# Split semaphore waits with loop-dependent thresholds across the token, state, router and expert phases

A Trainium2 kernel in raw Bass, reviewed for correctness before it was run.

## The reference

~~~python
import numpy as np
import jax
import jax.numpy as jnp
def _softmax(x, axis=-1):
    return jax.nn.softmax(x, axis=axis)
def _gelu(x):
    return jax.nn.gelu(x, approximate=True)
def _silu(x):
    return jax.nn.silu(x)
def _sigmoid(x):
    return jax.nn.sigmoid(x)
def _layernorm(x, axis=-1, eps=1e-05):
    m = jnp.mean(x, axis=axis, keepdims=True)
    v = jnp.var(x, axis=axis, keepdims=True)
    return (x - m) / jnp.sqrt(v + eps)
def _scatter_add(tgt, idx, src, axis=0):
    return tgt.at[idx].add(src)
def _segment_sum(src, seg, n):
    return jax.ops.segment_sum(src, seg, n)
kernel_name = 'mk_audio_tower_d1_tok_audfeat1024_r4_acee5c'
def setup_inputs(seed: int=0):
    np.random.seed(seed)
    _w = jnp.asarray
    def _rec_inputs():
        import jax
        import jax.numpy as jnp
        _rk = jax.random.key(seed)
        x = -0.000125008 + 0.999885 * jax.random.normal(jax.random.fold_in(_rk, 1), (128, 125, 256), jnp.float32)
        return x
    x = _rec_inputs()
    def _L0_tok_setup():
        import jax, jax.numpy as jnp
        import numpy as np
        H = 32
        DECAY = 0.9
        key = jax.random.key(seed)
        ks = jax.random.split(key, 6)
        B, T, D = (8, 1024, 256)
        x = jax.random.normal(ks[0], (B, T, D), dtype=jnp.float32)
        s = 1.0 / np.sqrt(D)
        Wv = jax.random.normal(ks[1], (D, D), dtype=jnp.float32) * s
        bv = jax.random.normal(ks[2], (D,), dtype=jnp.float32) * s
        Wo = jax.random.normal(ks[3], (D, D), dtype=jnp.float32) * s
        bo = jax.random.normal(ks[4], (D,), dtype=jnp.float32) * s
        w = jnp.asarray(DECAY ** np.arange(H), dtype=jnp.float32)
        decay_w = w / jnp.sum(w)
        return {'x': x, 'Wv': Wv, 'bv': bv, 'Wo': Wo, 'bo': bo, 'decay_w': decay_w}
    _L0_tok_all = _L0_tok_setup()
    _L0_tok_in = {k: v for k, v in _L0_tok_all.items() if k in ('Wv', 'bv', 'Wo', 'bo', 'decay_w')}
    del _L0_tok_all
    def _L0_attn_setup():
        import jax, jax.numpy as jnp
        import numpy as np
        import math
        H = 256
        NHALF = 32
        B = 4
        L = 1024
        DT_MIN, DT_MAX = (0.001, 0.1)
        def _kernel(log_dt, log_A_real, A_imag, C, L_len):
            dt = jnp.exp(log_dt)
            A = -jnp.exp(log_A_real) + 1j * A_imag
            Cc = C[..., 0] + 1j * C[..., 1]
            dtA = A * dt[:, None]
            Cw = Cc * (jnp.exp(dtA) - 1.0) / A
            l = jnp.arange(L_len)
            vand = jnp.exp(dtA[..., None] * l)
            K = 2.0 * jnp.einsum('hn,hnl->hl', Cw, vand).real
            return K
        key = jax.random.key(seed)
        k_x, k_dt, k_c, k_d = jax.random.split(key, 4)
        x = jax.random.normal(k_x, (B, L, H), dtype=jnp.float32)
        log_dt = jax.random.uniform(k_dt, (H,), dtype=jnp.float32) * (math.log(DT_MAX) - math.log(DT_MIN)) + math.log(DT_MIN)
        log_A_real = jnp.log(0.5 * jnp.ones((H, NHALF), dtype=jnp.float32))
        A_imag = math.pi * jnp.broadcast_to(jnp.arange(NHALF, dtype=jnp.float32), (H, NHALF))
        C = jax.random.normal(k_c, (H, NHALF, 2), dtype=jnp.float32) / math.sqrt(NHALF)
        D = jax.random.normal(k_d, (H,), dtype=jnp.float32)
        return {'x': x, 'log_dt': log_dt, 'log_A_real': log_A_real, 'A_imag': A_imag, 'C': C, 'D': D}
    _L0_attn_all = _L0_attn_setup()
    _L0_attn_in = {k: v for k, v in _L0_attn_all.items() if k in ('log_dt', 'log_A_real', 'A_imag', 'C', 'D')}
    del _L0_attn_all
    def _L0_ffn_setup():
        import jax, jax.numpy as jnp
        import numpy as np
        N_EMBD = 256
        N_EXPERTS = 8
        TOP_K = 2
        CAPACITY_FACTOR = 1.25
        key = jax.random.key(seed)
        ks = jax.random.split(key, 8)
        B, T, C, E, H = (8, 512, N_EMBD, N_EXPERTS, 4 * N_EMBD)
        w = lambda k, shape: jax.random.normal(k, shape, jnp.float32) * 0.02
        return {'x': jax.random.normal(ks[0], (B, T, C), jnp.float32), 'rW1': w(ks[1], (C, H)), 'rb1': jnp.zeros((H,), jnp.float32), 'rW2': w(ks[2], (H, H)), 'rb2': jnp.zeros((H,), jnp.float32), 'rW3': w(ks[3], (H, E)), 'rb3': jnp.zeros((E,), jnp.float32), 'eW1': w(ks[4], (E, C, H)), 'eb1': jnp.zeros((E, H), jnp.float32), 'eW2': w(ks[5], (E, H, C)), 'eb2': jnp.zeros((E, C), jnp.float32)}
    _L0_ffn_all = _L0_ffn_setup()
    _L0_ffn_in = {k: v for k, v in _L0_ffn_all.items() if k in ('rW1', 'rb1', 'rW2', 'rb2', 'rW3', 'rb3', 'eW1', 'eb1', 'eW2', 'eb2')}
    del _L0_ffn_all
    return {'x': x, 'L0_tok_Wv': _L0_tok_in['Wv'], 'L0_tok_bv': _L0_tok_in['bv'], 'L0_tok_Wo': _L0_tok_in['Wo'], 'L0_tok_bo': _L0_tok_in['bo'], 'L0_tok_decay_w': _L0_tok_in['decay_w'], 'L0_attn_log_dt': _L0_attn_in['log_dt'], 'L0_attn_log_A_real': _L0_attn_in['log_A_real'], 'L0_attn_A_imag': _L0_attn_in['A_imag'], 'L0_attn_C': _L0_attn_in['C'], 'L0_attn_D': _L0_attn_in['D'], 'L0_ffn_rW1': _L0_ffn_in['rW1'], 'L0_ffn_rb1': _L0_ffn_in['rb1'], 'L0_ffn_rW2': _L0_ffn_in['rW2'], 'L0_ffn_rb2': _L0_ffn_in['rb2'], 'L0_ffn_rW3': _L0_ffn_in['rW3'], 'L0_ffn_rb3': _L0_ffn_in['rb3'], 'L0_ffn_eW1': _L0_ffn_in['eW1'], 'L0_ffn_eb1': _L0_ffn_in['eb1'], 'L0_ffn_eW2': _L0_ffn_in['eW2'], 'L0_ffn_eb2': _L0_ffn_in['eb2']}
def reference(x, L0_tok_Wv, L0_tok_bv, L0_tok_Wo, L0_tok_bo, L0_tok_decay_w, L0_attn_log_dt, L0_attn_log_A_real, L0_attn_A_imag, L0_attn_C, L0_attn_D, L0_ffn_rW1, L0_ffn_rb1, L0_ffn_rW2, L0_ffn_rb2, L0_ffn_rW3, L0_ffn_rb3, L0_ffn_eW1, L0_ffn_eb1, L0_ffn_eW2, L0_ffn_eb2):
    import jax
    import jax.numpy as jnp
    def _L0_tok_ref(x, Wv, bv, Wo, bo, decay_w):
        import jax, jax.numpy as jnp
        import numpy as np
        H = 32
        DECAY = 0.9
        B, T, D = x.shape
        Hlen = decay_w.shape[0]
        x_pad = jnp.pad(x, ((0, 0), (Hlen, 0), (0, 0)))
        kernel = jnp.broadcast_to(decay_w[:, None, None], (Hlen, 1, D))
        s = jax.lax.conv_general_dilated(x_pad, kernel, window_strides=(1,), padding='VALID', dimension_numbers=('NWC', 'WIO', 'NWC'), feature_group_count=D)
        attended = s @ Wv.T + bv * jnp.sum(decay_w)
        return attended @ Wo.T + bo
    def _L0_attn_ref(x, log_dt, log_A_real, A_imag, C, D):
        import jax, jax.numpy as jnp
        import numpy as np
        import math
        H = 256
        NHALF = 32
        B = 4
        L = 1024
        DT_MIN, DT_MAX = (0.001, 0.1)
        def _kernel(log_dt, log_A_real, A_imag, C, L_len):
            dt = jnp.exp(log_dt)
            A = -jnp.exp(log_A_real) + 1j * A_imag
            Cc = C[..., 0] + 1j * C[..., 1]
            dtA = A * dt[:, None]
            Cw = Cc * (jnp.exp(dtA) - 1.0) / A
            l = jnp.arange(L_len)
            vand = jnp.exp(dtA[..., None] * l)
            K = 2.0 * jnp.einsum('hn,hnl->hl', Cw, vand).real
            return K
        xt = jnp.swapaxes(x, -1, -2)
        Lc = xt.shape[-1]
        K = _kernel(log_dt, log_A_real, A_imag, C, Lc)
        n = 2 * Lc
        Kf = jnp.fft.rfft(K.astype(jnp.float32), n=n)
        xf = jnp.fft.rfft(xt.astype(jnp.float32), n=n)
        y = jnp.fft.irfft(xf * Kf, n=n)[..., :Lc]
        y = y + xt * D[:, None]
        return jnp.swapaxes(y, -1, -2).astype(x.dtype)
    def _L0_ffn_ref(x, rW1, rb1, rW2, rb2, rW3, rb3, eW1, eb1, eW2, eb2):
        import jax, jax.numpy as jnp
        import numpy as np
        N_EMBD = 256
        N_EXPERTS = 8
        TOP_K = 2
        CAPACITY_FACTOR = 1.25
        B, T, C = x.shape
        E = rb3.shape[0]
        k = TOP_K
        capacity = int(T / E * CAPACITY_FACTOR)
        h = jax.nn.relu(x @ rW1 + rb1)
        h = jax.nn.relu(h @ rW2 + rb2)
        scales = jax.nn.softmax(h @ rW3 + rb3, axis=-1)
        topk_scales, topk_experts = jax.lax.top_k(scales, k)
        e_flat = topk_experts.reshape(B, T * k)
        onehot = jax.nn.one_hot(e_flat, E, dtype=jnp.int32)
        pos_excl = jnp.cumsum(onehot, axis=1) - onehot
        pos = jnp.take_along_axis(pos_excl, e_flat[..., None], axis=-1)[..., 0]
        keep = pos < capacity
        pos_c = jnp.where(keep, pos, capacity)
        b_idx = jnp.broadcast_to(jnp.arange(B)[:, None], (B, T * k))
        x_rep = jnp.repeat(x, k, axis=1)
        dispatched = jnp.zeros((E, B, capacity, C), x.dtype)
        dispatched = dispatched.at[e_flat, b_idx, pos_c].set(jnp.where(keep[..., None], x_rep, 0.0), mode='drop')
        hh = jax.nn.relu(jnp.einsum('ebnc,ech->ebnh', dispatched, eW1) + eb1[:, None, None, :])
        eout = jnp.einsum('ebnh,ehc->ebnc', hh, eW2) + eb2[:, None, None, :]
        gathered = eout[e_flat, b_idx, pos_c]
        gathered = jnp.where(keep[..., None], gathered, 0.0).reshape(B, T, k, C)
        out = jnp.sum(topk_scales[..., None] * gathered, axis=2)
        return out
    h = _L0_tok_ref(x, L0_tok_Wv, L0_tok_bv, L0_tok_Wo, L0_tok_bo, L0_tok_decay_w)
    h = h + _L0_attn_ref(_layernorm(h, axis=-1), L0_attn_log_dt, L0_attn_log_A_real, L0_attn_A_imag, L0_attn_C, L0_attn_D)
    h = h + _L0_ffn_ref(_layernorm(h, axis=-1), L0_ffn_rW1, L0_ffn_rb1, L0_ffn_rW2, L0_ffn_rb2, L0_ffn_rW3, L0_ffn_rb3, L0_ffn_eW1, L0_ffn_eb1, L0_ffn_eW2, L0_ffn_eb2)
    return h
_drawn_inputs = setup_inputs
def setup_inputs(seed=0):
    import zlib
    import numpy as np
    out = dict(_drawn_inputs(seed))
    spreads = {'L0_attn_log_A_real': (-0.6931471824645996, 0.6),
     'L0_ffn_rb1': (0.0, 0.601),
     'L0_ffn_rb2': (0.0, 0.441),
     'L0_ffn_rb3': (0.0, 0.49),
     'L0_ffn_eb1': (0.0, 0.8),
     'L0_ffn_eb2': (0.0, 0.703)}
    factors = {'L0_ffn_rW1': 3.397,
     'L0_ffn_rW2': 3.206,
     'L0_ffn_rW3': 3.06,
     'L0_ffn_eW1': 4.029,
     'L0_ffn_eW2': 3.139}
    for name, (base, spread) in spreads.items():
        noise = np.random.default_rng([zlib.crc32(name.encode()), seed]).standard_normal(out[name].shape)
        drawn = base * np.exp(spread * noise) if base else spread * noise
        out[name] = jnp.asarray(drawn.astype(out[name].dtype))
    for name, factor in factors.items():
        out[name] = (out[name] * factor).astype(out[name].dtype)
    return out
~~~

## The kernel before

This version passed the check below.

Parts that the change does not touch are left out, as marked.

~~~python
from contextlib import ExitStack
import concourse.bass as bass
from concourse import mybir
F32 = mybir.dt.float32
F32R = mybir.dt.float32r
BF16 = mybir.dt.bfloat16
I32 = mybir.dt.int32
ALU = mybir.AluOpType
ACT = mybir.ActivationFunctionType
AX = mybir.AxisListType.X
P = 128
B, TIN, C = 128, 125, 256
T = TIN + 1
TAPS = 32
NM = 32
CC = C // P
HID = 1024
HC = HID // P
E = 8
CAP = int(T / E * 1.25)
SL = E * CAP
HSL = SL // 2
EPS = 1e-5
GB = 4
NG = B // GB
GT = GB * T
PAIRS = B // 2
STEP = 4
TURNS = PAIRS // STEP
LPAD = 256
LOG2E = 1.4426950408889634
LN2_HI = 0.693145751953125
LN2_LO = 1.4286068203094172e-06
ROUND = 12582912.0
TWO_PI = 6.283185307179586
PI2_A = 6.28125
PI2_B = 0.0019350051879882812
PI2_C = 3.019915981956753e-07
PI_BELOW = 3.1415925
def wait(eng, sem, value):
    if isinstance(value, int) and value <= 0:
        return
    eng.wait_ge(sem, value)
class Chain:
    def __init__(self, eng, sem, base=0):
        self.eng, self.sem, self.base, self.n = eng, sem, base, 0
    def step(self, ins):
        ins.then_inc(self.sem, 1)
        self.n += 1
        self.eng.wait_ge(self.sem, self.base + self.n)
def split(chain, eng, hi, lo, src):
    chain.step(eng.tensor_copy(hi, src))
    chain.step(eng.tensor_tensor(lo, src, hi.bitcast(F32), ALU.subtract))
def matmul3(pe, out, w_hi, w_lo, x_hi, x_lo, start, stop):
    pe.matmul(out, w_hi, x_hi, start=start, stop=False)
    pe.matmul(out, w_hi, x_lo, start=False, stop=False)
# ... lines 57 to 76 left out
RSTD_STEPS = 2 + 4 * 4
def phase_tokens(nc, A, scratch, xn):
    h1_dram, kern_dram, taps_dram = scratch["h1"], scratch["kern"], scratch["taps"]
    with ExitStack() as ctx:
        def sb(name, shape, dt=F32):
            return ctx.enter_context(nc.sbuf_tensor(name, shape, dt))
        def sem(name):
            return ctx.enter_context(nc.semaphore(name))
# ... lines 85 to 122 left out
        NA, NB = 8, 16
# ... lines 124 to 130 left out
        AH = NA // 4
# ... lines 132 to 134 left out
        ps_s = [ctx.enter_context(nc.psum_tensor(f"ps_s{n}", [P, 512], F32)) for n in range(2)]
        ps_h = [ctx.enter_context(nc.psum_tensor(f"ps_h{n}", [P, 512], F32)) for n in range(2)]
        ps_w = [ctx.enter_context(nc.psum_tensor(f"ps_w{n}", [P, 512], F32)) for n in range(2)]
        ps_b = ctx.enter_context(nc.psum_tensor("ps_b", [P, 512], F32))
# ... lines 139 to 161 left out
        h1_ready = sem("h1_ready")
        stats_done = sem("stats_done")
        aggr_done = sem("aggr_done")
        rstd_chain = sem("rstd_chain")
        norm_ready = sem("norm_ready")
        norm_done = sem("norm_done")
        def load_x(sp, u, k):
# ... lines 169 to 205 left out
        def _(pool):
# ... lines 207 to 229 left out
            while m < NB:
                lo, mid = NB - 2 * m, NB - m
                if m == 1:
                    ch.step(pool.tensor_copy(vr[:, :, lo, :], zr[:]))
                    ch.step(pool.tensor_copy(vi[:, :, lo, :], zi[:]))
                else:
                    cmul(vr[:, :, lo:mid, :], vi[:, :, lo:mid, :], vr[:, :, mid:NB, :], vi[:, :, mid:NB, :],
                         wide(zr, m), wide(zi, m), q0[:, :, 0:m, :])
# ... lines 238 to 274 left out
        def _(act):
# ... lines 276 to 285 left out
            act.wait_ge(angles_ready, 1)
            act.activation(g["sin"][:], g["yi"][:], ACT.Sin).then_inc(sines_ready, 1)
            act.activation(g["cos"][:], g["t"][:], ACT.Sin).then_inc(sines_ready, 1)
            def turn(i, conv=True, norm=True):
                for k in range(STEP):
                    if conv:
                        u = i * STEP + k
                        act.wait_ge(conv_done, u + 1)
                        wait(act, proj_done, u - STEP + 1)
                        act.activation(s_hi[:, k], ps_s[k % 2][:, 0:2 * CC * T], ACT.Copy).then_inc(s_hi_ready, 1)
                    if norm:
                        v = (i - 2) * STEP + k
                        wait(act, norm_ready, i - 1)
                        for j in range(2):
                            n = 2 * k + j
                            act.activation(xn[:, bass.ds(2 * v + j, 1), :].rearrange("p o c -> p (o c)"), h1[:, k, j], ACT.Identity,
                                           bias=shift[:, n:n + 1], scale=rstd[:, n:n + 1]).then_inc(norm_done, 1)
            turn(0, norm=False)
            turn(1, norm=False)
            with act.Fori(2, TURNS) as i:
                turn(i)
            turn(TURNS, conv=False)
            turn(TURNS + 1, conv=False)
        @block.vector
        def _(dve):
# ... lines 311 to 372 left out
            def turn(i, conv=True, proj=True):
                for k in range(STEP):
# ... lines 375 to 378 left out
                                          ALU.subtract).then_inc(s_lo_ready, 1)
                    if proj:
                        v = (i - 1) * STEP + k
                        dve.wait_ge(proj_done, v + 1)
                        wait(dve, norm_done, 2 * (v - STEP + 1))
                        wait(dve, h1_stored[k], 16 * (i - 1))
                        bias = bias1[:].rearrange("p (o c) -> p o c", o=1).to_broadcast((T, 2, C))
                        dve.tensor_tensor(h1[:, k], ps_h[k % 2][0:T, :].rearrange("p (b c) -> p b c", b=2), bias,
                                          ALU.add).then_inc(h1_ready, 1)
                        dve.wait_ge(h1_ready, v + 1)
                        for j in range(2):
                            dve.bn_stats(stats[:, 2 * k + j, :], h1[:, k, j]).then_inc(stats_done, 1)
                        dve.wait_ge(stats_done, 2 * v + 2)
                        for j in range(2):
                            dve.bn_aggr(mv[:, 2 * k + j, :], stats[:, 2 * k + j, :]).then_inc(aggr_done, 1)
                if proj:
                    v = (i - 1) * STEP
                    dve.wait_ge(aggr_done, 2 * (v + STEP))
                    ch = Chain(dve, rstd_chain, (i - 1) * (RSTD_STEPS + 1))
                    ch.step(dve.tensor_copy(var[:], mv[:, :, 1]))
                    rstd_steps(ch, dve, var[:], rstd[:], newton[:], rstd[:].bitcast(I32), var[:].bitcast(I32))
                    dve.scalar_tensor_tensor(shift[:], mv[:, :, 0], -1.0, rstd[:], ALU.mult, ALU.mult)\
                       .then_inc(norm_ready, 1)
            turn(0, proj=False)
            turn(1)
# ... lines 404 to 451 left out
def phase_states(nc, scratch, xn):
    CH = 4
    UNITS = 8
    TURNS_B = C // (CH * UNITS)
    LD = 2
    SLOTS = UNITS // LD
    kern_dram, y_dram = scratch["kern"], scratch["y"]
    with ExitStack() as ctx:
        rows_in = ctx.enter_context(nc.sbuf_tensor("rows_in", [T, UNITS * CH, T], F32))
        toep = ctx.enter_context(nc.sbuf_tensor("toep", [T, UNITS * CH, T], F32))
        ps = [ctx.enter_context(nc.psum_tensor(f"ps_y{n}", [P, CH, P], F32)) for n in range(UNITS)]
        toep_loaded = [ctx.enter_context(nc.semaphore(f"toep_loaded{n}")) for n in range(SLOTS)]
        toep_ready = ctx.enter_context(nc.semaphore("toep_ready"))
        y_done = ctx.enter_context(nc.semaphore("y_done"))
        y_even = ctx.enter_context(nc.semaphore("y_even"))
        y_odd = ctx.enter_context(nc.semaphore("y_odd"))
        y_stored = ctx.enter_context(nc.semaphore("y_stored"))
        block = ctx.enter_context(nc.Block())
        def copy_out(eng, op, i, n, done):
            h = (i * UNITS + n) * CH
            eng.wait_ge(y_done, i * UNITS + n + 1)
            op(xn[:, :, bass.ds(h, CH)], ps[n][0:T].rearrange("p h b -> p b h")).then_inc(done, 1)
        @block.sync
        def _(sp):
            def turn(i):
                for s in range(SLOTS):
                    wait(sp, toep_ready, (i - 1) * SLOTS + s + 1)
                    h = (i * UNITS + s * LD) * CH
                    rows = bass.AP(kern_dram.tensor, h * LPAD, [[1, T], [LPAD, LD * CH], [1, T]])
                    sp.dma_start(rows_in[:, s * LD * CH:(s + 1) * LD * CH, :], rows)\
                      .then_inc(toep_loaded[s], 16)
            turn(0)
            with sp.Fori(1, TURNS_B) as i:
                turn(i)
            sp.wait_ge(y_even, C // CH // 2)
            sp.wait_ge(y_odd, C // CH // 2)
            for n in range(4):
                b = slice(n * B // 4, (n + 1) * B // 4)
                sp.dma_start(y_dram[:, b, :], xn[:, b, :]).then_inc(y_stored, 16)
            sp.wait_ge(y_stored, 64)
        @block.gpsimd
        def _(pool):
            def turn(i):
                for s in range(SLOTS):
                    pool.wait_ge(toep_loaded[s], 16 * (i + 1))
                    wait(pool, y_done, (i - 1) * UNITS + (s + 1) * LD)
                    h = slice(s * LD * CH, (s + 1) * LD * CH)
                    pool.tensor_copy(toep[:, h, :], rows_in[:, h, ::-1]).then_inc(toep_ready, 1)
            turn(0)
            with pool.Fori(1, TURNS_B) as i:
                turn(i)
        @block.tensor
        def _(pe):
            def turn(i):
                for n in range(UNITS):
                    if n % LD == 0:
                        pe.wait_ge(toep_ready, i * SLOTS + n // LD + 1)
                    wait(pe, y_odd if n % 2 else y_even, (i - 1) * (UNITS // 2) + n // 2 + 1)
                    for c in range(CH):
                        h = (i * UNITS + n) * CH + c
                        last = pe.matmul(ps[n][0:T, c, :], toep[:, n * CH + c, :], xn[:, :, bass.ds(h, 1)].rearrange("p b o -> p (b o)"),
                                         start=True, stop=True)
                    last.then_inc(y_done, 1)
            turn(0)
            with pe.Fori(1, TURNS_B) as i:
                turn(i)
        @block.vector
        def _(dve):
            def turn(i):
                for n in range(0, UNITS, 2):
                    copy_out(dve, dve.tensor_copy, i, n, y_even)
            turn(0)
# ... lines 524 to 526 left out
        def _(act):
            def turn(i):
                for n in range(1, UNITS, 2):
                    copy_out(act, act.copy, i, n, y_odd)
            turn(0)
            with act.Fori(1, TURNS_B) as i:
                turn(i)
def phase_router_weights(nc, A, w):
    with ExitStack() as ctx:
        raw1 = ctx.enter_context(nc.sbuf_tensor("raw1", [P, CC, HID], F32))
        raw2 = ctx.enter_context(nc.sbuf_tensor("raw2", [P, HC, HID], F32))
        raw3 = ctx.enter_context(nc.sbuf_tensor("raw3", [P, HC, E], F32))
        small_in = ctx.enter_context(nc.semaphore("small_in"))
        raw1_in = ctx.enter_context(nc.semaphore("raw1_in"))
        raw2_in = [ctx.enter_context(nc.semaphore(f"raw2_in{k}")) for k in range(HC)]
        hi_done = ctx.enter_context(nc.semaphore("router_hi_done"))
        made = ctx.enter_context(nc.semaphore("router_consts"))
# ... lines 544 to 573 left out
        def _(pool):
# ... lines 575 to 579 left out
            pool.affine_select(out=w["earlier"][:], in_=w["earlier"][:], compare_op=ALU.is_gt, fill=0.0, base=0,
                               pattern=[[1, T]], channel_multiplier=-1)
            pool.iota(w["slot_no"][:], pattern=[[0, GB * E], [1, CAP]], base=0, channel_multiplier=0,
                      allow_small_or_imprecise_dtypes=True)
            pool.iota(w["rank"][:], pattern=[[0, GB], [-1, E]], base=E, channel_multiplier=0,
                      allow_small_or_imprecise_dtypes=True)
def phase_router(nc, scratch, w, place, gate):
    h1_dram, y_dram, h2_dram, rows_dram = scratch["h1"], scratch["y"], scratch["h2"], scratch["rows"]
    NT = HC
    RELU = 4
    MM = 4
    with ExitStack() as ctx:
        def sb(name, shape, dt=F32):
            return ctx.enter_context(nc.sbuf_tensor(name, shape, dt))
        def sem(name):
            return ctx.enter_context(nc.semaphore(name))
# ... lines 596 to 608 left out
        xT_lo = sb("xT_lo", [P, CC, GT], F32R)
        relu = sb("relu", [P, RELU, GT])
        a1_hi = sb("a1_hi", [P, HC, GT], F32R)
        a1_lo = sb("a1_lo", [P, HC, GT], F32R)
# ... lines 613 to 624 left out
        m2 = sb("m2", [T, GB])
        onehot = sb("onehot", [T, GB * E, CAP], F32R)
        rows = sb("rows", [P, CC, E, GB, CAP])
        ps_m = [ctx.enter_context(nc.psum_tensor(f"ps_m{n}", [P, 512], F32)) for n in range(MM)]
        ps_x = [ctx.enter_context(nc.psum_tensor(f"ps_x{n}", [P, 512], F32)) for n in range(3)]
        ps_l = ps_x[2]
        ps_r = ctx.enter_context(nc.psum_tensor("ps_r", [P, 512], F32))
# ... lines 632 to 646 left out
        xT_ready = sem("xT_ready")
        tile_done = sem("tile_done")
        relu_done = sem("relu_done")
        hi_ready = sem("hi_ready")
        lo_ready = sem("lo_ready")
        logT_done = sem("logT_done")
        logT_copied = sem("logT_copied")
# ... lines 654 to 659 left out
        pos_done = sem("pos_done")
        onehot_ready = sem("onehot_ready")
        rows_done = sem("rows_done")
        rows_copied = sem("rows_copied")
        rows_stored = sem("rows_stored")
        block = ctx.enter_context(nc.Block())
        TILES = 2 * NT
        ROUTE_STEPS = 19
        PIECES = GB * CC
        def bank_of(piece):
            n = piece % 3 * SL
            return ps_x[piece // 3][:, n:n + SL]
        def groups(eng, turn, before, after):
            before()
            turn(0, route=False)
            with eng.Fori(1, NG - 1) as g:
                turn(g)
            turn(NG - 1, prep=False)
            after()
        @block.sync
        def _(sp):
# ... lines 681 to 687 left out
            def store_rows(g):
                wait(sp, rows_copied, PIECES * (g + 1))
                sp.dma_start(rows_dram[:, :, bass.ds(g * GB * CAP, GB * CAP)],
                             rows[:].rearrange("p c e b s -> p (c e) (b s)")).then_inc(rows_stored, 16)
            load(0)
# ... lines 693 to 707 left out
        def _(act):
            def norm(g):
                wait(act, norm_ready, g + 1)
                wait(act, x2_lo_ready, g)
                wait(act, xT_done, g)
# ... lines 713 to 719 left out
            def relus(g, layer, tiles):
                bias = w["rb1"] if layer == 0 else w["rb2"]
                for t in tiles:
                    n = g * TILES + layer * NT + t
                    act.wait_ge(tile_done, n + 1)
                    wait(act, lo_ready, n - RELU + 1)
                    act.activation(relu[:, t % RELU], ps_m[t % MM][:, 0:GT], ACT.Relu,
                                   bias=bias[:, t:t + 1]).then_inc(relu_done, 1)
            def copy_logT(g):
# ... lines 729 to 768 left out
            groups(act, turn, before, after)
        @block.vector
        def _(dve):
            def stats_of(g):
                wait(dve, h1_in, 16 * (g + 1))
                wait(dve, y_in, 16 * (g + 1))
                wait(dve, h2_stored, 16 * g)
                wait(dve, norm_done, GB * g)
                dve.tensor_tensor(h2[:], h1[:], y[:], ALU.add).then_inc(h2_ready, 1)
                wait(dve, h2_ready, g + 1)
                for b in range(GB):
                    dve.bn_stats(stats[:, b, :], h2[:, b]).then_inc(stats_done, 1)
                wait(dve, stats_done, GB * (g + 1))
                for b in range(GB):
                    dve.bn_aggr(mv[:, b, :], stats[:, b, :]).then_inc(aggr_done, 1)
                wait(dve, aggr_done, GB * (g + 1))
                ch = Chain(dve, prep_chain, g * (RSTD_STEPS + 1))
                ch.step(dve.tensor_copy(var[:], mv[:, :, 1]))
                rstd_steps(ch, dve, var[:], rstd[:], newton[:], rstd[:].bitcast(I32), var[:].bitcast(I32))
                dve.scalar_tensor_tensor(shift[:], mv[:, :, 0], -1.0, rstd[:], ALU.mult, ALU.mult)\
                   .then_inc(norm_ready, 1)
            def split_xT(g):
                wait(dve, xT_hi_ready, CC * (g + 1))
                for c in range(CC):
                    dve.tensor_tensor(xT_lo[:, c], ps_x[c][:, 0:GT], xT_hi[:, c].bitcast(F32), ALU.subtract)\
                       .then_inc(xT_ready, 1)
            def splits(g, layer, tiles):
                hi, lo = (a1_hi, a1_lo) if layer == 0 else (a2_hi, a2_lo)
                for t in tiles:
                    n = g * TILES + layer * NT + t
                    dve.wait_ge(relu_done, n + 1)
                    if layer == 1 and t == 0:
                        wait(dve, logT_done, g)
                    dve.tensor_copy(hi[:, t], relu[:, t % RELU]).then_inc(hi_ready, 1)
                    dve.wait_ge(hi_ready, n + 1)
                    dve.tensor_tensor(lo[:, t], relu[:, t % RELU], hi[:, t].bitcast(F32), ALU.subtract)\
                       .then_inc(lo_ready, 1)
            def split_x2(g):
                wait(dve, x2_hi_ready, g + 1)
# ... lines 808 to 836 left out
            def slots(g):
# ... lines 838 to 845 left out
                dve.tensor_tensor(onehot[:], w["slot_no"][0:T],
                                  at.rearrange("p (n o) -> p n o", o=1).to_broadcast((T, GB * E, CAP)),
                                  ALU.is_equal).then_inc(onehot_ready, 1)
            def turn(g, route=True, prep=True):
                splits(g, 0, range(NT))
# ... lines 851 to 872 left out
        def _(pe):
# ... lines 874 to 882 left out
            def layer(g, n_layer, tiles):
                w_hi, w_lo = (w["w1_hi"], w["w1_lo"]) if n_layer == 0 else (w["w2_hi"], w["w2_lo"])
                x_hi, x_lo = (xT_hi, xT_lo) if n_layer == 0 else (a1_hi, a1_lo)
                chunks = CC if n_layer == 0 else HC
                for t in tiles:
                    n = g * TILES + n_layer * NT + t
# ... lines 889 to 891 left out
                    for k in range(chunks):
                        if n_layer == 1 and t == 0:
                            wait(pe, lo_ready, g * TILES + k + 1)
                        o = slice(t * P, (t + 1) * P)
                        last = matmul3(pe, ps_m[t % MM][:, 0:GT], w_hi[:, k, o], w_lo[:, k, o], x_hi[:, k], x_lo[:, k],
                                       k == 0, k == chunks - 1)
                    last.then_inc(tile_done, 1)
            def logits(g):
                wait(pe, lo_ready, (g + 1) * TILES)
                wait(pe, rows_copied, PIECES * g)
                for k in range(HC):
                    pe.matmul(ps_l[0:2 * E, 0:GT], w["w3"][:, k, :], a2_hi[:, k], start=(k == 0), stop=False)
                    last = pe.matmul(ps_l[0:E, 0:GT], w["w3"][:, k, 0:E], a2_lo[:, k], start=False, stop=(k == HC - 1))
                last.then_inc(logT_done, 1)
            def transpose_logits(g):
                wait(pe, logT_copied, g + 1)
                wait(pe, onehot_ready, g)
                for b in range(GB):
                    last = pe.transpose(ps_r[0:T, b * 2 * E:(b + 1) * 2 * E], logT[:, b * T:(b + 1) * T],
                                        w["ident"][0:2 * E, 0:2 * E])
                last.then_inc(logit_done, 1)
            def positions(g):
                wait(pe, chosen_ready, g + 1)
                pe.matmul(pos_ps, w["earlier"][:], chosen_bf[:], start=True, stop=True).then_inc(pos_done, 1)
            def gather(g):
                wait(pe, onehot_ready, g + 1)
                wait(pe, x2_lo_ready, g + 1)
                for n in range(PIECES):
                    c, b = n // GB, n % GB
# ... lines 921 to 949 left out
def phase_experts(nc, A, scratch, w):
    rows_dram, out_dram = scratch["rows"], scratch["slots"]
    SPT = 4
    TPE = -(-CAP // SPT)
    MM = 4
    RELU = 4
    N = SPT * B
    assert B == P and N == 512
    def slots_of(j):
        return min(SPT, CAP - j * SPT)
    with ExitStack() as ctx:
        def sb(name, shape, dt=F32):
            return ctx.enter_context(nc.sbuf_tensor(name, shape, dt))
        def sem(name):
            return ctx.enter_context(nc.semaphore(name))
# ... lines 965 to 969 left out
        w2_lo = [sb(f"d_w2_lo{n}", [P, HC, C], F32R) for n in range(2)]
        rows = sb("d_rows", [P, CC, B * CAP])
        x_hi = [sb(f"d_x_hi{n}", [P, CC, N], F32R) for n in range(2)]
        x_lo = [sb(f"d_x_lo{n}", [P, CC, N], F32R) for n in range(2)]
        a_hi = [sb(f"d_a_hi{n}", [P, HC, N], F32R) for n in range(2)]
        a_lo = [sb(f"d_a_lo{n}", [P, HC, N], F32R) for n in range(2)]
        relu = sb("d_relu", [P, RELU, N])
        out = sb("d_out", [P, SPT, C])
        b1_rows = sb("b1_rows", [E * HC, P])
        b1 = sb("d_b1", [P, E * HC])
        b2 = sb("d_b2", [P, 2, C])
        ps_m = [ctx.enter_context(nc.psum_tensor(f"ps_d{n}", [P, 512], F32)) for n in range(MM)]
        ps_o = [ctx.enter_context(nc.psum_tensor(f"ps_o{n}", [P, 512], F32)) for n in range(SPT)]
# ... lines 983 to 991 left out
        x_ready = sem("d_x_ready")
        tile_done = sem("d_tile_done")
        relu_done = sem("d_relu_done")
        hi_ready = sem("d_hi_ready")
        lo_ready = sem("d_lo_ready")
        out_done = sem("d_out_done")
        out_ready = sem("d_out_ready")
        out_stored = [sem(f"d_out_stored{n}") for n in range(SPT)]
        block = ctx.enter_context(nc.Block())
        def in_turns(eng, turn):
            turn(0, first=True)
            with eng.Fori(1, E // 2 - 1) as i:
                turn(i)
            turn(E // 2 - 1, last=True)
        def before(e, j):
            return (e, j - 1) if j else (e - 1, TPE - 1)
        @block.sync
        def _(sp):
# ... lines 1010 to 1017 left out
            def load_rows(e):
                wait(sp, x_ready, TPE * e)
                sp.dma_start(rows[:], rows_dram.rearrange("p (c e) n -> p c e n", c=CC)[:, :, bass.ds(e, 1), :]
                             .rearrange("p c o n -> p c (o n)")).then_inc(rows_in, 16)
            def store(e, j):
                for r in range(slots_of(j)):
                    wait(sp, out_ready, e * CAP + j * SPT + r + 1)
                    sp.dma_start(out_dram[bass.ds(e * CAP + j * SPT + r, 1)].rearrange("o b c -> b (o c)"), out[:, r])\
                      .then_inc(out_stored[r], 16)
            sp.dma_start(b1_rows[:], A["L0_ffn_eb1"].rearrange("e (k p) -> (e k) p", p=P)).then_inc(b1_in, 16)
            load_w(0)
            load_rows(0)
            def turn(i, first=False, last=False):
                for q in range(2):
                    e = 2 * i + q
                    for j in range(TPE):
                        if j == 0:
                            wait(sp, out_ready, (e - 1) * CAP)
                            load_b2(e, q)
                            if not (last and q == 1):
                                load_w(e + 1)
                        if not (first and q == 0 and j == 0):
                            store(*before(e, j))
                        if j == 3 and not (last and q == 1):
                            load_rows(e + 1)
            in_turns(sp, turn)
            store(E - 1, TPE - 1)
            for r in range(SPT):
                sp.wait_ge(out_stored[r], 16 * E * (TPE if r < slots_of(TPE - 1) else TPE - 1))
        @block.gpsimd
        def _(pool):
            def split_w(e, q):
                wait(pool, w_in, 32 * (e + 1))
                wait(pool, out_done, (e - 1) * CAP)
                pool.tensor_copy(w1_hi[q][:], w1_raw[:]).then_inc(w_hi_done, 1)
                pool.tensor_copy(w2_hi[q][:], w2_raw[:]).then_inc(w_hi_done, 1)
                wait(pool, w_hi_done, 2 * (e + 1))
                pool.tensor_tensor(w1_lo[q][:], w1_raw[:], w1_hi[q][:].bitcast(F32), ALU.subtract).then_inc(w_ready, 1)
                pool.tensor_tensor(w2_lo[q][:], w2_raw[:], w2_hi[q][:].bitcast(F32), ALU.subtract).then_inc(w_ready, 1)
            def split_x(e, j, q):
                n = slots_of(j)
                if j == 0:
                    wait(pool, rows_in, 16 * (e + 1))
                wait(pool, tile_done, HC * (e * TPE + j - 1))
                s = (q * TPE + j) % 2
                for c in range(CC):
                    src = rows[:, c].rearrange("p (b s) -> p s b", s=CAP)[:, j * SPT:j * SPT + n, :]
                    hi = x_hi[s][:, c, 0:n * B].rearrange("p (s b) -> p s b", s=n)
                    pool.tensor_copy(hi, src).then_inc(x_hi_done, 1)
                wait(pool, x_hi_done, CC * (e * TPE + j + 1))
                for c in range(CC):
                    src = rows[:, c].rearrange("p (b s) -> p s b", s=CAP)[:, j * SPT:j * SPT + n, :]
                    hi = x_hi[s][:, c, 0:n * B].rearrange("p (s b) -> p s b", s=n)
                    lo = x_lo[s][:, c, 0:n * B].rearrange("p (s b) -> p s b", s=n)
                    ins = pool.tensor_tensor(lo, src, hi.bitcast(F32), ALU.subtract)
                ins.then_inc(x_ready, 1)
            split_w(0, 0)
            def turn(i, first=False, last=False):
                for q in range(2):
                    for j in range(TPE):
                        split_x(2 * i + q, j, q)
                        if j == 2 and not (last and q == 1):
                            split_w(2 * i + q + 1, 1 - q)
            in_turns(pool, turn)
        @block.scalar
        def _(act):
            act.wait_ge(b1_done, 1)
            act.copy(b1[:], ps_m[0][:, 0:E * HC]).then_inc(b1_ready, 1)
            act.wait_ge(b1_ready, 1)
            def turn(i, first=False, last=False):
                for q in range(2):
                    for j in range(TPE):
                        e, n = 2 * i + q, slots_of(j) * B
                        for t in range(HC):
                            m = (e * TPE + j) * HC + t
                            act.wait_ge(tile_done, m + 1)
                            wait(act, lo_ready, m - RELU + 1)
                            act.activation(relu[:, t % RELU, 0:n], ps_m[t % MM][:, 0:n], ACT.Relu,
                                           bias=b1[:, bass.ds(e * HC + t, 1)]).then_inc(relu_done, 1)
            in_turns(act, turn)
        @block.vector
        def _(dve):
            def splits(e, j, q):
                n, s = slots_of(j) * B, (q * TPE + j) % 2
                for t in range(HC):
                    m = (e * TPE + j) * HC + t
                    dve.wait_ge(relu_done, m + 1)
                    dve.tensor_copy(a_hi[s][:, t, 0:n], relu[:, t % RELU, 0:n]).then_inc(hi_ready, 1)
                    dve.wait_ge(hi_ready, m + 1)
                    dve.tensor_tensor(a_lo[s][:, t, 0:n], relu[:, t % RELU, 0:n], a_hi[s][:, t, 0:n].bitcast(F32),
                                      ALU.subtract).then_inc(lo_ready, 1)
            def add_bias(e, j, q):
                if j == 0:
                    wait(dve, b2_in[q], 16 * (e // 2 + 1) if isinstance(e, int) else 8 * (e - q) + 16)
                for r in range(slots_of(j)):
                    wait(dve, out_done, e * CAP + j * SPT + r + 1)
                    wait(dve, out_stored[r], 16 * (e * (TPE if r < slots_of(TPE - 1) else TPE - 1) + j))
                    dve.tensor_tensor(out[:, r], ps_o[r][:, 0:C], b2[:, q], ALU.add).then_inc(out_ready, 1)
            def turn(i, first=False, last=False):
                for q in range(2):
                    for j in range(TPE):
                        e = 2 * i + q
                        splits(e, j, q)
                        if not (first and q == 0 and j == 0):
                            add_bias(*before(e, j), q if j else 1 - q)
            in_turns(dve, turn)
            add_bias(E - 1, TPE - 1, 1)
        @block.tensor
        def _(pe):
# ... lines 1127 to 1129 left out
            def layer1(e, j, q):
                n, s = slots_of(j) * B, (q * TPE + j) % 2
                wait(pe, x_ready, e * TPE + j + 1)
                if j == 0:
                    wait(pe, w_ready, 2 * (e + 1))
                for t in range(HC):
                    m = (e * TPE + j) * HC + t
                    wait(pe, relu_done, m - MM + 1)
                    for k in range(CC):
                        o = slice(t * P, (t + 1) * P)
                        last = matmul3(pe, ps_m[t % MM][:, 0:n], w1_hi[q][:, k, o], w1_lo[q][:, k, o],
                                       x_hi[s][:, k, 0:n], x_lo[s][:, k, 0:n], k == 0, k == CC - 1)
                    last.then_inc(tile_done, 1)
            def layer2(e, j, q):
                s = (q * TPE + j) % 2
                wait(pe, lo_ready, (e * TPE + j + 1) * HC)
                for r in range(slots_of(j)):
                    here = e * CAP + j * SPT + r
                    past = here - SPT if j or r >= slots_of(TPE - 1) else here - slots_of(TPE - 1)
                    if j == 0 and r >= slots_of(TPE - 1):
                        past = here - slots_of(TPE - 1) - SPT
                    wait(pe, out_ready, past + 1)
                    rows_at = slice(r * B, (r + 1) * B)
                    for k in range(HC):
                        last = matmul3(pe, ps_o[r][:, 0:C], a_hi[s][:, k, rows_at], a_lo[s][:, k, rows_at],
                                       w2_hi[q][:, k], w2_lo[q][:, k], k == 0, k == HC - 1)
                    last.then_inc(out_done, 1)
            def turn(i, first=False, last=False):
                for q in range(2):
                    for j in range(TPE):
                        e = 2 * i + q
                        layer1(e, j, q)
                        if not (first and q == 0 and j == 0):
                            layer2(*before(e, j), q if j else 1 - q)
            in_turns(pe, turn)
            layer2(E - 1, TPE - 1, 1)
def phase_combine(nc, scratch, w, place, gate, result):
    h2_dram, slots_dram = scratch["h2"], scratch["slots"]
    STEP_E = 4
    TURNS_E = NG // STEP_E
    with ExitStack() as ctx:
        def sb(name, shape, dt=F32):
            return ctx.enter_context(nc.sbuf_tensor(name, shape, dt))
        def sem(name):
            return ctx.enter_context(nc.semaphore(name))
        hot = sb("e_hot", [T, STEP_E, GB * E, CAP])
        mix = sb("e_mix", [T, STEP_E, GB * E, CAP])
        mixT = sb("e_mixT", [HSL, STEP_E, 2, GT])
        slots = sb("e_slots", [HSL, STEP_E, 2, GB * C])
        h2 = sb("e_h2", [T, STEP_E, GB, C])
        out = sb("e_out", [T, STEP_E, GB, C])
        ps_t = [[ctx.enter_context(nc.psum_tensor(f"ps_t{n}{h}", [P, 512], F32)) for h in range(2)] for n in range(2)]
        ps_c = [[ctx.enter_context(nc.psum_tensor(f"ps_c{n}{h}", [P, 512], F32)) for h in range(2)] for n in range(2)]
# ... lines 1183 to 1191 left out
        block = ctx.enter_context(nc.Block())
        def in_turns(eng, turn, first_full=1):
            turn(0, mixing=False)
            for i in range(1, first_full):
                turn(i)
            with eng.Fori(first_full, TURNS_E) as i:
                turn(i)
            turn(TURNS_E, mix=False)
# ... lines 1200 to 1295 left out
def build(nc, A, result):
    scratch = {
        "taps": nc.dram_tensor("taps_scratch", (1, LPAD), F32).ap(),
        "kern": nc.dram_tensor("kern_scratch", (C, LPAD), F32).ap(),
        "h1": nc.dram_tensor("h1_scratch", (T, B, C), F32).ap(),
        "y": nc.dram_tensor("y_scratch", (T, B, C), F32).ap(),
        "h2": nc.dram_tensor("h2_scratch", (T, B, C), F32).ap(),
        "rows": nc.dram_tensor("rows_scratch", (P, CC * E, B * CAP), F32).ap(),
        "slots": nc.dram_tensor("slots_scratch", (SL, B, C), F32).ap(),
    }
    with nc.sbuf_tensor("xn", [T, B, C], F32) as xn:
        phase_tokens(nc, A, scratch, xn)
        phase_states(nc, scratch, xn)
    with ExitStack() as ctx:
        def sb(name, shape, dt=F32):
            return ctx.enter_context(nc.sbuf_tensor(name, shape, dt))
# ... lines 1312 to 1315 left out
        with ExitStack() as router:
            def rsb(name, shape, dt=F32R):
                return router.enter_context(nc.sbuf_tensor(name, shape, dt))
# ... lines 1319 to 1326 left out
_INS = ["x", "L0_tok_Wv", "L0_tok_bv", "L0_tok_Wo", "L0_tok_bo", "L0_tok_decay_w", "L0_attn_log_dt",
        "L0_attn_log_A_real", "L0_attn_A_imag", "L0_attn_C", "L0_attn_D", "L0_ffn_rW1", "L0_ffn_rb1", "L0_ffn_rW2",
        "L0_ffn_rb2", "L0_ffn_rW3", "L0_ffn_rb3", "L0_ffn_eW1", "L0_ffn_eb1", "L0_ffn_eW2", "L0_ffn_eb2"]
def kernel(**inputs):
# ... lines 1331 to 1335 left out
    for name in _INS:
        a = _np.ascontiguousarray(inputs[name])
        arrays[f"in_{name}"] = a
        args[name] = nc.dram_tensor(f"in_{name}", a.shape, mybir.dt.from_np(a.dtype), kind="ExternalInput").ap()
    result = nc.dram_tensor("result", (B, T, C), F32, kind="ExternalOutput").ap()
# ... lines 1341 to 1344 left out
~~~

## The change

The change adds a helper, `wait_apart`, that follows a register-valued semaphore wait with a second wait on the same semaphore for the constant 1. The loop-dependent wait then stands apart from the instruction it guards, and the constant wait is the one next to that instruction. Eight waits use it, ahead of normalisations, `bn_aggr`, kernel-row flips, logit transposes, weight and row splits, and expert relus. Python-integer thresholds still go through `wait` and are unchanged.

~~~diff
--- before.py
+++ after.py
@@ -40,8 +40,14 @@
 def wait(eng, sem, value):
     if isinstance(value, int) and value <= 0:
         return
     eng.wait_ge(sem, value)
+def wait_apart(eng, sem, value):
+    if not isinstance(value, int):
+        eng.wait_ge(sem, value)
+        eng.wait_ge(sem, 1)
+    else:
+        wait(eng, sem, value)
 class Chain:
     def __init__(self, eng, sem, base=0):
         self.eng, self.sem, self.base, self.n = eng, sem, base, 0
     def step(self, ins):
@@ -294,9 +300,9 @@
                         wait(act, proj_done, u - STEP + 1)
                         act.activation(s_hi[:, k], ps_s[k % 2][:, 0:2 * CC * T], ACT.Copy).then_inc(s_hi_ready, 1)
                     if norm:
                         v = (i - 2) * STEP + k
-                        wait(act, norm_ready, i - 1)
+                        wait_apart(act, norm_ready, i - 1)
                         for j in range(2):
                             n = 2 * k + j
                             act.activation(xn[:, bass.ds(2 * v + j, 1), :].rearrange("p o c -> p (o c)"), h1[:, k, j], ACT.Identity,
                                            bias=shift[:, n:n + 1], scale=rstd[:, n:n + 1]).then_inc(norm_done, 1)
@@ -387,9 +393,9 @@
                                           ALU.add).then_inc(h1_ready, 1)
                         dve.wait_ge(h1_ready, v + 1)
                         for j in range(2):
                             dve.bn_stats(stats[:, 2 * k + j, :], h1[:, k, j]).then_inc(stats_done, 1)
-                        dve.wait_ge(stats_done, 2 * v + 2)
+                        wait_apart(dve, stats_done, 2 * v + 2)
                         for j in range(2):
                             dve.bn_aggr(mv[:, 2 * k + j, :], stats[:, 2 * k + j, :]).then_inc(aggr_done, 1)
                 if proj:
                     v = (i - 1) * STEP
@@ -493,9 +499,9 @@
         def _(pool):
             def turn(i):
                 for s in range(SLOTS):
                     pool.wait_ge(toep_loaded[s], 16 * (i + 1))
-                    wait(pool, y_done, (i - 1) * UNITS + (s + 1) * LD)
+                    wait_apart(pool, y_done, (i - 1) * UNITS + (s + 1) * LD)
                     h = slice(s * LD * CH, (s + 1) * LD * CH)
                     pool.tensor_copy(toep[:, h, :], rows_in[:, h, ::-1]).then_inc(toep_ready, 1)
             turn(0)
             with pool.Fori(1, TURNS_B) as i:
@@ -777,9 +783,9 @@
                 dve.tensor_tensor(h2[:], h1[:], y[:], ALU.add).then_inc(h2_ready, 1)
                 wait(dve, h2_ready, g + 1)
                 for b in range(GB):
                     dve.bn_stats(stats[:, b, :], h2[:, b]).then_inc(stats_done, 1)
-                wait(dve, stats_done, GB * (g + 1))
+                wait_apart(dve, stats_done, GB * (g + 1))
                 for b in range(GB):
                     dve.bn_aggr(mv[:, b, :], stats[:, b, :]).then_inc(aggr_done, 1)
                 wait(dve, aggr_done, GB * (g + 1))
                 ch = Chain(dve, prep_chain, g * (RSTD_STEPS + 1))
@@ -904,9 +910,9 @@
                     last = pe.matmul(ps_l[0:E, 0:GT], w["w3"][:, k, 0:E], a2_lo[:, k], start=False, stop=(k == HC - 1))
                 last.then_inc(logT_done, 1)
             def transpose_logits(g):
                 wait(pe, logT_copied, g + 1)
-                wait(pe, onehot_ready, g)
+                wait_apart(pe, onehot_ready, g)
                 for b in range(GB):
                     last = pe.transpose(ps_r[0:T, b * 2 * E:(b + 1) * 2 * E], logT[:, b * T:(b + 1) * T],
                                         w["ident"][0:2 * E, 0:2 * E])
                 last.then_inc(logit_done, 1)
@@ -1047,9 +1053,9 @@
         @block.gpsimd
         def _(pool):
             def split_w(e, q):
                 wait(pool, w_in, 32 * (e + 1))
-                wait(pool, out_done, (e - 1) * CAP)
+                wait_apart(pool, out_done, (e - 1) * CAP)
                 pool.tensor_copy(w1_hi[q][:], w1_raw[:]).then_inc(w_hi_done, 1)
                 pool.tensor_copy(w2_hi[q][:], w2_raw[:]).then_inc(w_hi_done, 1)
                 wait(pool, w_hi_done, 2 * (e + 1))
                 pool.tensor_tensor(w1_lo[q][:], w1_raw[:], w1_hi[q][:].bitcast(F32), ALU.subtract).then_inc(w_ready, 1)
@@ -1057,9 +1063,9 @@
             def split_x(e, j, q):
                 n = slots_of(j)
                 if j == 0:
                     wait(pool, rows_in, 16 * (e + 1))
-                wait(pool, tile_done, HC * (e * TPE + j - 1))
+                wait_apart(pool, tile_done, HC * (e * TPE + j - 1))
                 s = (q * TPE + j) % 2
                 for c in range(CC):
                     src = rows[:, c].rearrange("p (b s) -> p s b", s=CAP)[:, j * SPT:j * SPT + n, :]
                     hi = x_hi[s][:, c, 0:n * B].rearrange("p (s b) -> p s b", s=n)
@@ -1090,9 +1096,9 @@
                         e, n = 2 * i + q, slots_of(j) * B
                         for t in range(HC):
                             m = (e * TPE + j) * HC + t
                             act.wait_ge(tile_done, m + 1)
-                            wait(act, lo_ready, m - RELU + 1)
+                            wait_apart(act, lo_ready, m - RELU + 1)
                             act.activation(relu[:, t % RELU, 0:n], ps_m[t % MM][:, 0:n], ACT.Relu,
                                            bias=b1[:, bass.ds(e * HC + t, 1)]).then_inc(relu_done, 1)
             in_turns(act, turn)
         @block.vector
~~~

## The check

The check is the build for the chip, then a run in the instruction-level simulator with its race detector on. The run must end, and the outputs must be finite and agree with the reference within bounds. The ways it can end:

A. it passes
B. a data race: two accesses to the same memory (SBUF, PSUM or DRAM) that nothing orders, a PSUM bank conflict among them
C. a semaphore race: a wait that different increments can meet, or an increment or clear that is not ordered with a wait and can change what the wait sees
D. deadlock or hang: instructions wait on each other for ever, whether the build finds the cycle, the simulator stops, or the run times out
E. NaN or inf turns up in an output or on the way
F. wrong values: finite, but they differ from the reference by more than the check allows
G. a read of memory that was never written or still holds another tile's data, or an access out of bounds
H. the build refuses the kernel: no space, an operand or instruction that the hardware rules do not allow, or a check of the builder such as low-precision accumulation
I. the chip stops the program with an error

## The review, before the run

The change touches no buffer, shape, dtype or increment. It can only make an engine wait longer. The test at each site is therefore whether the threshold is at least 1 on the first trip of the `Fori`. If it is, the added `eng.wait_ge(sem, 1)` is already met. If the threshold is 0 there, `wait` used to pass freely, and the added wait now demands an increment that may not have a producer yet.

**Sites checked, using the first symbolic trip**
- `norm_ready, i - 1` on ScalarE: the loop is `Fori(2, TURNS)`, so the first value is 1. Safe.
- `stats_done, 2 * v + 2` in the token phase: `turn(1)` is unrolled, and `v` is never negative, so the value is at least 2. Safe.
- `y_done, (i - 1) * UNITS + (s + 1) * LD`: at `i = 1`, `s = 0` the value is 2. The non-positive values belong to `turn(0)`, which uses integers and skips the wait. Safe.
- `stats_done, GB * (g + 1)` in the router: at least 4. Safe.
- `out_done, (e - 1) * CAP`: `e = 1` comes from the unrolled turn as an integer and gives 0, which is skipped. The first symbolic `e` is 3, which gives 38 with `CAP = 19`. Safe.
- `tile_done, HC * (e * TPE + j - 1)`: the first symbolic value is `8 * (2 * 5 - 1) = 72`. Safe.
- `lo_ready, m - RELU + 1`: the first symbolic `m` is 80, so the value is 77. Safe.

**The doubtful site: `wait_apart(pe, onehot_ready, g)` in `transpose_logits`**

The argument `g` need not be the turn number. `groups` runs `turn(0, route=False)`, then `Fori(1, NG - 1)`, then `turn(NG - 1, prep=False)`, then `after()`. Turn 0 has nothing to route, and work remains after the last turn. So routing in turn `g` must serve group `g - 1`, with `after()` routing the last group.

The waits fit this. `logits` needs `lo_ready` at `(g + 1) * TILES`, which is all splits of its group. `splits` delays layer 1 of group `g` until `logT_done` reaches `g`. Logits and their transposes therefore fit naturally into the next turn.

The body of PE's `turn` is not shown, so this is an inference. If it holds, the first loop trip calls `transpose_logits(g - 1)` with a symbolic value equal to 0:
- The old `wait_ge(onehot_ready, 0)` passed at once.
- The new pair is `wait_ge(onehot_ready, 0)` followed by `wait_ge(onehot_ready, 1)`.

The only increment of `onehot_ready` is in VectorE's `slots`. For group 0 that comes after `pos_done`. `positions(0)` on PE waits for `chosen_ready`, and the expert choice needs the transposed logits announced by `logit_done`. `logit_done` is incremented by the last transpose, which sits behind the new wait.

PE thus waits for an increment that depends on its own later instruction. No earlier increment exists, because turn 0 skipped routing. PE stops, and VectorE, ScalarE and the stores stop behind it. The `isinstance` guard cannot help, because it skips zero only for Python integers.

If `transpose_logits` were called with the turn's own `g`, the first symbolic value would be 1 and the added wait would ask nothing beyond the register wait. The `route=False` and `after()` structure makes that unlikely.

**Other risks**
- Races: no ordering is removed, and each of these semaphores is incremented by one engine only. The second wait on the same semaphore adds no ambiguity.
- Build: consecutive waits on one engine already occur in the passing version, for example `small` pairs such as `w_in` then `out_done` in `split_w`. A constant wait adds no new form.
- Numerics and uninitialised reads: unchanged, since no data instruction moved.

The place that deserves the least trust is the first in-loop trip of `transpose_logits`.

Chances: A 19%, B 1%, C 2%, D 75%, E 0.5%, F 0.5%, G 0.5%, H 1%, I 0.5%.

Forecast: D

## The result

The version deadlocked.

~~~text
DeadlockException: Deadlock detected!
simulate(): machine quiescent with 42 timeline(s) still parked — deadlock:
  core 0 I-13635: parked on SemWait { wait: SyncWait { sync_type: semaphore, id: 185, ant_name: Some("rows_copied"), wait_mode: sem_ge_reg, wait_value: None, wait_reg: Some("SP_tmp_2202") }, receive_overhead_ns: 0 }
  core 0 I-13642: parked on DeviceAcquire { device: Engine { engine: DVE, component: WAIT_STAGE }, role: OTHER, parts: DeviceParts { mask: 65535, mode: 0 } }
  core 0 I-2374: parked on SemWait { wait: SyncWait { sync_type: semaphore, id: 178, ant_name: Some("exp_ready"), wait_mode: sem_ge_reg, wait_value: None, wait_reg: Some("Activation_Activation_groups_fori_2313_i_snap_2316") }, receive_overhead_ns: 8 }
  core 0 I-2376: parked on DeviceAcquire { device: Engine { engine: Activation, component: WAIT_STAGE }, role: OTHER, parts: DeviceParts { mask: 65535, mode: 0 } }
  core 0 I-2769: parked on SemWait { wait: SyncWait { sync_type: semaphore, id: 176, ant_name: Some("logit_done"), wait_mode: sem_ge_reg, wait_value: None, wait_reg: Some("DVE_DVE_groups_fori_2706_i_snap_2709") }, receive_overhead_ns: 7 }
  core 0 I-3620: parked on DeviceAcquire { device: Engine { engine: PE, component: WAIT_STAGE }, role: OTHER, parts: DeviceParts { mask: 65535, mode: 0 } }
  core 0 I-3620: parked on SemWait { wait: SyncWait { sync_type: semaphore, id: 183, ant_name: Some("onehot_ready"), wait_mode: sem_ge_imm, wait_value: Some(1), wait_reg: None }, receive_overhead_ns: 29 }
  core 0 I-3621: parked on DeviceAcquire { device: Engine { engine: PE, component: WAIT_STAGE }, role: OTHER, parts: DeviceParts { mask: 65535, mode: 0 } }
  core 0 I-3622: parked on DeviceAcquire { device: Engine { engine: PE, component: WAIT_STAGE }, role: OTHER, parts: DeviceParts { mask: 65535, mode: 0 } }
  core 0 I-3623: parked on DeviceAcquire { device: Engine { engine: PE, component: WAIT_STAGE }, role: OTHER, parts: DeviceParts { mask: 65535, mode: 0 } }
  core 0 I-3625: parked on DeviceAcquire { device: Engine { engine: PE, component: WAIT_STAGE }, role: OTHER, parts: DeviceParts { mask: 65535, mode: 0 } }
  core 0 I-3626: parked on DeviceAcquire { device: Engine { engine: PE, component: WAIT_STAGE }, role: OTHER, parts: DeviceParts { mask: 65535, mode: 0 } }
  core 0 I-3627: parked on DeviceAcquire { device: Engine { engine: PE, component: WAIT_STAGE }, role: OTHER, parts: DeviceParts { mask: 65535, mode: 0 } }
  core 0 I-3628: parked on DeviceAcquire { device: Engine { engine: PE, component: WAIT_STAGE }, role: OTHER, parts: DeviceParts { mask: 65535, mode: 0 } }
[cut]
~~~

## The repair

A later version passed the same check. Against the failing version:

~~~diff
--- before.py
+++ after.py
@@ -37,20 +37,21 @@
 PI2_B = 0.0019350051879882812
 PI2_C = 3.019915981956753e-07
 PI_BELOW = 3.1415925
 def wait(eng, sem, value):
     if isinstance(value, int) and value <= 0:
         return
     eng.wait_ge(sem, value)
 def wait_apart(eng, sem, value):
     if not isinstance(value, int):
+        value = eng.snap(value)
+        eng.wait_ge(sem, 1)
         eng.wait_ge(sem, value)
-        eng.wait_ge(sem, 1)
     else:
         wait(eng, sem, value)
 class Chain:
     def __init__(self, eng, sem, base=0):
         self.eng, self.sem, self.base, self.n = eng, sem, base, 0
     def step(self, ins):
         ins.then_inc(self.sem, 1)
         self.n += 1
         self.eng.wait_ge(self.sem, self.base + self.n)
@@ -904,20 +905,20 @@
                     last.then_inc(tile_done, 1)
             def logits(g):
                 wait(pe, lo_ready, (g + 1) * TILES)
                 wait(pe, rows_copied, PIECES * g)
                 for k in range(HC):
                     pe.matmul(ps_l[0:2 * E, 0:GT], w["w3"][:, k, :], a2_hi[:, k], start=(k == 0), stop=False)
                     last = pe.matmul(ps_l[0:E, 0:GT], w["w3"][:, k, 0:E], a2_lo[:, k], start=False, stop=(k == HC - 1))
                 last.then_inc(logT_done, 1)
             def transpose_logits(g):
-                wait(pe, logT_copied, g + 1)
-                wait_apart(pe, onehot_ready, g)
+                wait_apart(pe, logT_copied, g + 1)
+                wait(pe, onehot_ready, g)
                 for b in range(GB):
                     last = pe.transpose(ps_r[0:T, b * 2 * E:(b + 1) * 2 * E], logT[:, b * T:(b + 1) * T],
                                         w["ident"][0:2 * E, 0:2 * E])
                 last.then_inc(logit_done, 1)
             def positions(g):
                 wait(pe, chosen_ready, g + 1)
                 pe.matmul(pos_ps, w["earlier"][:], chosen_bf[:], start=True, stop=True).then_inc(pos_done, 1)
             def gather(g):
                 wait(pe, onehot_ready, g + 1)
~~~

## Which parts matter

Each of these was run through the same check:

- only the part of the repair at lines 46 to 47 (from `eng.wait_ge(sem, value)`) of the failing version: deadlocked, as before
- only the part of the repair at lines 913 to 914 (from `wait(pe, logT_copied, g + 1)`) of the failing version: passed the check

## Why

**The fault.** `wait_apart` adds `eng.wait_ge(sem, 1)` after a register-valued wait. That asks for nothing new only where the register value is already at least 1. In `transpose_logits` the line `wait_apart(pe, onehot_ready, g)` breaks this rule. There `g` is the index of the group being routed, and routing runs one turn behind. The value is therefore 0 on the first trip of the loop.

The helper skips zero only when the threshold is a Python integer. Inside the `Fori` it is a register, so both waits are emitted. The first wait, for 0, passes at once. The second demands an increment that does not exist yet.

**Code order.** On PE, `transpose_logits` has the wait on `logT_copied`, then the waits on `onehot_ready`, then the transposes, then `last.then_inc(logit_done, 1)`. On VectorE, the wait for `logit_done` comes before the `onehot` write of that group. That write is the only increment of `onehot_ready` in the code shown.

**Who waits for whom.** The message shows both ends:
- PE is the waiter at I-3620: `onehot_ready`, `sem_ge_imm`, `Some(1)`.
- VectorE is the holder of that increment, and it is parked at I-2769 on `logit_done` against its loop register.
- `logit_done` comes from the PE transposes queued behind I-3620.

ScalarE, parked on `exp_ready`, and SP, parked on `rows_copied`, are also stuck. SP's wait fits the store of rows that were never gathered.

**Which trip.** The constant wait is unmet, so `onehot_ready` is still 0. The register wait ahead of it in program order was passed, so its value was at most 0. `groups` runs `before()`, then `turn(0, route=False)` and then `eng.Fori(1, NG - 1)`. The first symbolic turn is 1, and a threshold of 0 there means the group index is the turn minus one. This also agrees with VectorE waiting for `logit_done` at the bare loop register, which is `g + 1` for that group.

**The repair.** Two parts were run separately.
- Lines 913 to 914 alone pass. They put `onehot_ready` back under plain `wait`, where a register value of 0 passes, and move `wait_apart` to `logT_copied, g + 1`. That threshold is 1 for group 0, so the constant wait asks nothing beyond the register wait.
- Lines 46 to 47 alone still deadlock. Adding `eng.snap(value)` and swapping the two waits leaves the demand for 1 in place, whichever order they come in. This part of the repair does not cure the fault: the constant wait stays at the `onehot_ready` site.

This is a cure. The `onehot_ready` threshold is again exactly what the version before the change used, and no ordering is lost. The run with lines 913 to 914 alone also keeps the helper in its failing form at the other seven sites and passes, so those sites do not deadlock. Reverting only the `onehot_ready` line to `wait`, without touching `logT_copied`, should be enough as well (not run).

**What is not settled.** The body of the router's PE `turn` function and most of VectorE's are left out. The delayed group index and VectorE's order are read from the semaphore state and the parked waits. The message is cut, and why I-3620 appears twice, once for the wait stage, is not explained by it. What `snap` was meant to achieve is not shown.

## On a chip

It would hang on a chip too: the engines meet only through semaphores, and here PE and VectorE each wait for an increment that lies behind the other's wait. This rests on the code and on the Trainium skill's "Debugging Trainium Hangs", which names an unsatisfiable set of semaphore waits as a cause of kernel hangs. No chip run is shown.

## The review in hindsight

The review was right in letter, site and cycle. The deciding step was to test every site with the first symbolic value of its `Fori`, and to ask whether a threshold of 0 had been passing freely. That separated seven safe sites from `wait_apart(pe, onehot_ready, g)`. The passing run, which keeps the helper at those seven, agrees.

It also read the lag of the group index correctly from `turn(0, route=False)` and `after()`, with the PE turn body left out, and it marked this as an inference. The register wait that passed while `onehot_ready` was still 0 confirms it.

The cycle it traced went through `pos_done`, `chosen_ready` and `logit_done`. The tool shows a shorter form, with VectorE parked directly on `logit_done`. That is a difference of detail and not an error.

## What to carry to other kernels

When a wait gains a constant floor, evaluate the original threshold on the first trip of every runtime loop. A threshold of 0 is a free pass, and a floor of 1 turns it into a real dependency. A guard that skips non-positive Python integers does nothing for register values. In software-pipelined turns, check whether the argument is the turn number or the delayed group index, and whether the increment now demanded lies behind the waiter's own later instructions.
